# A change to a kernel

A Trainium2 kernel in Tile for eight cores. Each change is traced through the code before it is run; then its result is given, and at the end why.

## The inputs

From the reference program:

~~~python
kernel_name = 'mk_sandwich_d1_jaxref_r4_050e3d'
_drawn_inputs = setup_float32
def setup_float32(seed: int=0):
    np.random.seed(seed)
    _w = jnp.asarray
    def _L0_attn_setup():
        import jax, jax.numpy as jnp
        import numpy as np
        H = 1024
        D = H // 4
        key = jax.random.key(0)
        k1, k2, k3, k4, k5 = jax.random.split(key, 5)
        x = jax.random.normal(k1, (4, 1024, H), dtype=jnp.float32)
        s_in = 1.0 / np.sqrt(H)
        Wqkv = jax.random.normal(k2, (H, 3 * D), dtype=jnp.float32) * s_in
        bqkv = jax.random.normal(k3, (3 * D,), dtype=jnp.float32) * 0.01
        Wo = jax.random.normal(k4, (D, H), dtype=jnp.float32) * (1.0 / np.sqrt(D))
        bo = jax.random.normal(k5, (H,), dtype=jnp.float32) * 0.01
        return {'x': x, 'Wqkv': Wqkv, 'bqkv': bqkv, 'Wo': Wo, 'bo': bo}
    _L0_attn_in = _L0_attn_setup()
    def _L0_ffn_setup():
        import jax, jax.numpy as jnp
        import numpy as np
        D = 1024
        F = 2752
        B, S = (4, 512)
        key = jax.random.key(0)
        k_x, k_g, k_u, k_d = jax.random.split(key, 4)
        scale = 0.02
        return {'x': jax.random.normal(k_x, (B, S, D), dtype=jnp.float32), 'W_gate': jax.random.normal(k_g, (F, D), dtype=jnp.float32) * scale, 'W_up': jax.random.normal(k_u, (F, D), dtype=jnp.float32) * scale, 'W_down': jax.random.normal(k_d, (D, F), dtype=jnp.float32) * scale}
    _L0_ffn_in = _L0_ffn_setup()
    _d = {'L0_attn_x': _L0_attn_in['x'], 'L0_attn_Wqkv': _L0_attn_in['Wqkv'], 'L0_attn_bqkv': _L0_attn_in['bqkv'], 'L0_attn_Wo': _L0_attn_in['Wo'], 'L0_attn_bo': _L0_attn_in['bo'], 'L0_ffn_W_gate': _L0_ffn_in['W_gate'], 'L0_ffn_W_up': _L0_ffn_in['W_up'], 'L0_ffn_W_down': _L0_ffn_in['W_down']}
    _x0 = _d['L0_attn_x']
    _d['L0_attn_x'] = jax.random.normal(jax.random.fold_in(jax.random.key(0), 1), (1, 2048, 1024), dtype=_x0.dtype)
    del _x0
    return _d
def setup_float32(seed=0):
    import zlib
    import numpy as np
    out = dict(_drawn_inputs(seed))
    spreads = {}
    factors = {}
    for name, (base, spread) in spreads.items():
        noise = np.random.default_rng([zlib.crc32(name.encode()), seed]).standard_normal(out[name].shape)
        drawn = base * np.exp(spread * noise) if base else spread * noise
        out[name] = jnp.asarray(drawn.astype(out[name].dtype))
    for name, factor in factors.items():
        out[name] = (out[name] * factor).astype(out[name].dtype)
    return out
def setup_inputs():
    return {k: jnp.asarray(v).astype(jnp.bfloat16) for k, v in setup_float32(0).items()}
~~~

## The kernel

This version passes the check below.

~~~python
import contextlib
from concourse import mybir
from concourse.libnrt import get_dma_mask_from_physical, logical_to_physical_core_id
from concourse.libnrt import PhysicalAddress
from concourse.masks import make_identity
BF = mybir.dt.bfloat16
F32 = mybir.dt.float32
ACT = mybir.ActivationFunctionType
ALU = mybir.AluOpType
AX = mybir.AxisListType
CORES = ("core_a", "core_b", "hbm")
GROUP = [list(range(8))]
P = 128
NT = 22
CH = [0, 8, 14, 22]
D1 = 11
EPS = 1e-5
OUT_ENGINES = 8
def input_shard_spec():
    return {
        "L0_attn_x": (None, CORES, None),
        "L0_ffn_W_gate": (None, CORES),
        "L0_ffn_W_up": (None, CORES),
        "L0_ffn_W_down": (CORES, None),
    }
def route_to_first(arm):
    first = arm.logical - arm.logical % 8
    dst = logical_to_physical_core_id(first, arm.node_id_4 & 1, trn_type="TRN2")
    mask = get_dma_mask_from_physical(arm.pa.phys, dst)
    taken = [e for e in range(16) if mask >> e & 1][-OUT_ENGINES:]
    assert len(taken) == OUT_ENGINES
    pa = PhysicalAddress.from_phys(dst, node_id=arm.node_id_4)
    return pa, sum(1 << e for e in taken)
def kernel(tc, ins, outs):
    nc = tc.nc
    out = outs[0]
    x_in = ins["L0_attn_x"]
    wqkv_in, bqkv_in = ins["L0_attn_Wqkv"], ins["L0_attn_bqkv"]
    wo_in, bo_in = ins["L0_attn_Wo"], ins["L0_attn_bo"]
    wg_in, wu_in, wd_in = ins["L0_ffn_W_gate"], ins["L0_ffn_W_up"], ins["L0_ffn_W_down"]
    ET = mybir.EngineType
    def after(inst, earlier, why):
        tc.add_manual_dep(inst.ins, earlier.ins.name,
                          mybir.DependencyInfo(mybir.DependencyClass.Sync, mybir.DependencyReason.DATA), reason=why)
    es = contextlib.ExitStack()
    with es:
        keep = es.enter_context(tc.sbuf_pool(name="keep", bufs=1))
        natp = es.enter_context(tc.sbuf_pool(name="natp", bufs=1))
        ps_s = es.enter_context(tc.psum_pool(name="ps_s", bufs=4))
        ps_t = es.enter_context(tc.psum_pool(name="ps_t", bufs=2))
        ps_a = es.enter_context(tc.psum_pool(name="ps_a", bufs=2))
        ev_g = keep.tile([P, 8, 2752], BF, name="ev_g")
        ev_u = keep.tile([P, 8, 2752], BF, name="ev_u")
        ev_d = keep.tile([P, 8, NT, P], BF, name="ev_d")
        ev_k = keep.tile([P, 8, 2, 256], BF, name="ev_k")
        ev_v = keep.tile([P, 8, 2, 256], BF, name="ev_v")
        wt1 = keep.tile([P, 2, D1 * P], BF, name="wt1")
        wt2 = keep.tile([P, 2, D1 * P], BF, name="wt2")
        nat2 = keep.tile([P, NT * P], BF, name="nat2")
        xb = keep.tile([P, 2, 1024], BF, name="xb")
        qt = keep.tile([P, 2, 256], BF, name="qt")
        vst = keep.tile([P, 2, 256], BF, name="vst")
        bo2 = keep.tile([2, 1024], BF, name="bo2")
        bv = keep.tile([P, 256], BF, name="bv")
        bqk_b = keep.tile([P, 4], BF, name="bqk_b")
        bqk = keep.tile([P, 4], F32, name="bqk")
        ident = keep.tile([P, P], BF, name="ident")
        mhalf = keep.tile([P, 1], F32, name="mhalf")
        stats = keep.tile([P, 2, 12], F32, name="stats")
        mv = keep.tile([P, 2, 3, 2], F32, name="mv")
        rs = keep.tile([P, 2, 3, 1], F32, name="rs")
        mx = keep.tile([P, 2, 7], F32, name="mx")
        sm = keep.tile([P, 2, 8], F32, name="sm")
        hl = keep.tile([P, 2, 2], BF, name="hl")
        cv = keep.tile([P, 2, 4], F32, name="cv")
        wo = natp.tile([P, 2, 1024], BF, tag="wo", name="wo")
        nat0 = natp.tile([P, NT * P], BF, tag="n0", name="nat0")
        nat1 = natp.tile([P, NT * P], BF, tag="n1", name="nat1")
        xn = wt2[:, :, 0:1024]
        es.enter_context(tc.manual_schedule(engines={ET.PE, ET.Activation, ET.DVE, ET.Pool, ET.SP}))
        def flat(ap):
            return ap.rearrange("p a b -> p (a b)")
        def load_nat(dst, src, c, at=0):
            j0, j1 = CH[c], min(CH[c + 1], 21)
            done = nc.sync.dma_start(out=dst[:, (j0 - at) * P:(j1 - at) * P].rearrange("p (j d) -> p j d", j=j1 - j0),
                                     in_=src[0:2688, :].rearrange("(p j) d -> p j d", j=21)[:, j0:j1, :])
            if c == 2:
                nc.sync.dma_start(out=dst[0:64, (21 - at) * P:(22 - at) * P], in_=src[2688:2752, :])
            return done
        def ln_half(t, h, src, eps=None):
            nc.vector.bn_stats(stats[:, t, 6 * h:6 * h + 6], src)
            if h == 1 and eps is None:
                nc.vector.tensor_scalar_add(stats[:, t, 2:3], stats[:, t, 2:3], 1024.0 * EPS)
            elif h == 1:
                nc.vector.tensor_tensor(out=stats[:, t, 2:3], in0=stats[:, t, 2:3], in1=eps, op=ALU.add)
        def inv_sqrt(dst, src):
            nc.gpsimd.tensor_tensor(out=dst, in0=src, in1=mhalf[:], op=ALU.pow)
        def ln_finish(t, i):
            nc.vector.bn_aggr(mv[:, t, i, :], stats[:, t, :])
            inv_sqrt(rs[:, t, i, :], mv[:, t, i, 1:2])
        def transpose8(dst, src_blocks, copies, pool=ps_t, tag="pt"):
            n = len(src_blocks) // len(copies)
            pt = pool.tile([P, 8, P], BF, tag=tag, name="pt")
            for j, s in enumerate(src_blocks):
                nc.tensor.transpose(pt[:, j, :], s, ident[:])
            for i, copy in enumerate(copies):
                copy(dst[:, i * n:(i + 1) * n, :], pt[:, i * n:(i + 1) * n, :])
        coll = tc.collective(
            replica_groups=GROUP, shared_outs=[ev_k[:], ev_v[:], ev_g[:], ev_u[:], ev_d[:]], sems=12)
        def bcast(i, dst, src):
            inc = cc.remote_dma_broadcast_einops(dst, src, remote_sem=cc.sems[i], repeat="R p f -> S p R f")
            cc.wait_inc(cc.sems[i], inc, acquire=[dst])
        with tc.sbuf_pool(name="early", bufs=1) as ep:
            wqkv = ep.tile([P, 8, 768], BF, name="wqkv")
            xnT = ep.tile([P, 8, 256], BF, name="xnT")
            kst = ep.tile([P, 2, 256], BF, name="kst")
            wq_src = wqkv_in.rearrange("(k p) f -> p k f", p=P)
            def load_w(c):
                nc.sync.dma_start(out=wqkv[:, :, c * 256:(c + 1) * 256], in_=wq_src[:, :, c * 256:(c + 1) * 256])
            for t in range(2):
                for eng, hs in ((nc.sync, slice(0, 512)), (nc.scalar, slice(512, 1024))):
                    eng.dma_start(out=xb[:, t, hs], in_=x_in[0, t * P:(t + 1) * P, hs])
            load_nat(nat0, wg_in, 0)
            load_nat(nat1, wu_in, 0)
            load_w(1)
            load_w(0)
            load_w(2)
            load_nat(nat0, wg_in, 1)
            wo_load = nc.sync.dma_start(out=wo[:], in_=wo_in.rearrange("(k p) c -> p k c", p=P))
            load_nat(nat1, wu_in, 1)
            nc.scalar.dma_start(out=bqk_b[:], in_=bqkv_in[0:512].rearrange("(k p) -> p k", p=P))
            nc.scalar.dma_start(out=bv[:], in_=bqkv_in[512:768].unsqueeze(0).broadcast_to([P, 256]))
            nc.scalar.dma_start(out=bo2[:], in_=bo_in[:].unsqueeze(0).broadcast_to([2, 1024]))
            nc.vector.memset(kst[:], 0.0)
            warm = ps_s.tile([P, 512], F32, tag="s", name="warm")
            def warm_up(n):
                for i in range(n):
                    nc.tensor.matmul(warm[:], lhsT=kst[:, 0, 0:P], rhs=flat(kst[:]), start=True, stop=True)
            warm_up(9)
            make_identity(nc, ident[:])
            nc.gpsimd.memset(mhalf[:], -0.5)
            cc = coll.__enter__()
            def gu_part(slot, natt, c, copy, pool=ps_t, tag="pt", at=0):
                lo, hi = CH[c], CH[c + 1]
                for j0 in range(lo, hi, 8):
                    j1 = min(j0 + 8, hi)
                    pt = pool.tile([P, 8, P], BF, tag=tag, name="pt")
                    for j in range(j0, j1):
                        if j < 21:
                            nc.tensor.transpose(pt[:, j - j0, :], natt[:, (j - at) * P:(j - at + 1) * P], ident[:])
                        else:
                            nc.tensor.transpose(pt[:, j - j0, 0:64], natt[0:64, (j - at) * P:(j - at + 1) * P],
                                                ident[0:64, 0:64])
                    n = min(j1 * P, 2752) - j0 * P
                    done = copy(slot[:, (j0 - lo) * P:(j0 - lo) * P + n], flat(pt[:])[:, 0:n])
                return done
            def gu_send(slot, sem, ev, c):
                lo, hi = CH[c], CH[c + 1]
                w = min(hi * P, 2752) - lo * P
                bcast(sem, ev[:, :, lo * P:lo * P + w], slot[:, 0:w])
            gu_part(wt1[:, 0, :], nat0, 0, nc.scalar.copy, ps_a, "acc")
            gu_part(wt1[:, 1, :], nat1, 0, nc.scalar.copy, ps_a, "acc")
            ln_half(0, 0, xb[:, 0, 0:512])
            ln_half(0, 1, xb[:, 0, 512:1024])
            ln_half(1, 0, xb[:, 1, 0:512])
            ln_finish(0, 0)
            ln_half(1, 1, xb[:, 1, 512:1024])
            ln_finish(1, 0)
            nc.gpsimd.tensor_copy(bqk[:], bqk_b[:])
            for t in range(2):
                nc.vector.tensor_scalar(out=xn[:, t, :], in0=xb[:, t, :], scalar1=mv[:, t, 0, 0:1],
                                        scalar2=rs[:, t, 0, :], op0=ALU.subtract, op1=ALU.mult)
            for t in range(2):
                transpose8(xnT[:, :, t * P:(t + 1) * P], [xn[:, t, k * P:(k + 1) * P] for k in range(8)],
                           [nc.vector.tensor_copy])
            for t in range(2):
                kps = ps_s.tile([P, 2, P], F32, tag="s", name="kps")
                for dh in range(2):
                    for k in range(8):
                        nc.tensor.matmul(kps[:, dh, :], lhsT=wqkv[:, k, 256 + dh * P:256 + (dh + 1) * P],
                                         rhs=xnT[:, k, t * P:(t + 1) * P], start=(k == 0), stop=(k == 7))
                for dh in range(2):
                    kdone = nc.scalar.activation(kst[:, t, dh * P:(dh + 1) * P], kps[:, dh, :], ACT.Identity,
                                                 bias=bqk[:, 2 + dh:3 + dh])
                bcast(t, ev_k[:, :, t, :], kst[:, t, :])
            after(wo_load, kdone, "K first")
            for dh in range(2):
                qps = ps_s.tile([P, 256], F32, tag="s", name="qps")
                for k in range(8):
                    nc.tensor.matmul(qps[:], lhsT=wqkv[:, k, dh * P:(dh + 1) * P],
                                     rhs=xnT[:, k, :], start=(k == 0), stop=(k == 7))
                nc.scalar.activation(qt[:, dh, :], qps[:], ACT.Identity, bias=bqk[:, dh:dh + 1])
            def value_rows(t):
                vps = ps_a.tile([P, 256], F32, tag="acc", name="vps")
                for k in range(8):
                    nc.tensor.matmul(vps[:], lhsT=xnT[:, k, t * P:(t + 1) * P],
                                     rhs=wqkv[:, k, 512:768], start=(k == 0), stop=(k == 7))
                nc.vector.tensor_tensor(out=vst[:, t, :], in0=vps[:], in1=bv[:], op=ALU.add)
                bcast(2 + t, ev_v[:, :, t, :], vst[:, t, :])
            value_rows(0)
            def one_bank():
                return ps_s.tile([P, 512], F32, tag="s", name="s")
            def scores(t, i):
                s = one_bank()
                for dh in range(2):
                    nc.tensor.matmul(s[:], lhsT=qt[:, dh, t * P:(t + 1) * P],
                                     rhs=ev_k[:, 2 * i:2 * i + 2, :, dh * P:(dh + 1) * P],
                                     start=(dh == 0), stop=(dh == 1))
                return s
            def row_max(t, i, s):
                nc.vector.reduce_max(mx[:, t, i:i + 1], s[:], axis=AX.X)
                if i == 1:
                    nc.vector.tensor_scalar(out=mx[:, t, 4:5], in0=mx[:, t, 0:1], scalar1=mx[:, t, 1:2],
                                            scalar2=-1.0 / 16.0, op0=ALU.max, op1=ALU.mult)
                elif i > 1:
                    nc.vector.scalar_tensor_tensor(out=mx[:, t, 8 - i:9 - i], in0=mx[:, t, i:i + 1], scalar=-1.0 / 16.0,
                                                   in1=mx[:, t, 4:5] if i == 2 else mx[:, t, 6:7],
                                                   op0=ALU.mult, op1=ALU.min)
            sA, prA, sB, prB = [], [], [], []
            for i in range(4):
                sA.append(scores(0, i))
                row_max(0, i, sA[i])
            value_rows(1)
            gu_send(wt1[:, 0, :], 4, ev_g, 0)
            gu_send(wt1[:, 1, :], 5, ev_u, 0)
        lp = es.enter_context(tc.sbuf_pool(name="late", bufs=1, reuse_waits="tile"))
        prT = lp.tile([P, 16, P], BF, tag="prT", name="prT")
        oT = lp.tile([P, 2, P], BF, name="oT")
        denT = lp.tile([2, P], BF, name="denT")
        att = [None, None]
        x2 = [None, None]
        def exps(t, c, s):
            pr = lp.tile([P, 1024], BF, tag="pr", bufs=2, name="pr")
            for b in range(2):
                i = 2 * c + b
                nc.scalar.activation(pr[:, b * 512:(b + 1) * 512], s[i][:], ACT.Exp, bias=mx[:, t, 4 + c:5 + c],
                                     scale=1.0 / 16.0, accum_out=sm[:, t, i:i + 1])
            return pr
        def rescale(t, pr):
            nc.vector.tensor_scalar_mul(pr[:], pr[:], sm[:, t, 4:5])
        def factor(t):
            nc.scalar.activation(sm[:, t, 4:5], mx[:, t, 4:5], ACT.Exp, bias=mx[:, t, 5:6], scale=-1.0)
        def filler(n, pool=ps_t, tag="pt"):
            pt = pool.tile([P, 512], F32, tag=tag, name="filler")
            for i in range(n):
                nc.tensor.matmul(pt[:], lhsT=qt[:, 0, 0:P], rhs=flat(qt[:]), start=True, stop=True)
        def prob_T(g, pr, copies, pool=ps_t, tag="pt"):
            transpose8(prT[:, 8 * g:8 * g + 8, :], [pr[:, j * P:(j + 1) * P] for j in range(8)], copies, pool, tag)
        def denominators(t):
            den, part = sm[:, t, 5:6], sm[:, t, 7:8]
            nc.vector.tensor_tensor(out=part, in0=sm[:, t, 2:3], in1=sm[:, t, 3:4], op=ALU.add)
            nc.vector.tensor_tensor(out=den, in0=sm[:, t, 0:1], in1=sm[:, t, 1:2], op=ALU.add)
            yield
            nc.vector.scalar_tensor_tensor(out=den, in0=den, scalar=sm[:, t, 4:5], in1=part,
                                           op0=ALU.mult, op1=ALU.add)
            yield
            nc.vector.tensor_copy(hl[:, t, 0:1], den)
            nc.vector.scalar_tensor_tensor(out=sm[:, t, 6:7], in0=den, scalar=1024.0 * EPS, in1=den,
                                           op0=ALU.mult, op1=ALU.mult)
            yield
            nc.vector.tensor_tensor(out=hl[:, t, 1:2], in0=den, in1=hl[:, t, 0:1], op=ALU.subtract)
            nc.vector.tensor_scalar_mul(part, sm[:, t, 6:7], -1.0 / 1024.0)
            yield
        def den_row(t, copy, pool=ps_t, tag="pt"):
            dps = pool.tile([P, P], F32, tag=tag, name="dps")
            nc.tensor.matmul(dps[0:2, :], lhsT=hl[:, t, :], rhs=ident[:], start=True, stop=True)
            copy(denT[:], dps[0:2, :])
        def values(ops, copies, first=0, between=None):
            for dh in range(2):
                for i in range(16):
                    kb = (first + i) % 16
                    if between is not None and dh == 1 and i == 12:
                        between()
                    nc.tensor.matmul(ops[dh], lhsT=ev_v[:, kb // 2, kb % 2, dh * P:(dh + 1) * P],
                                     rhs=prT[:, kb, :], start=(i == 0), stop=(i == 15))
            for dh in range(2):
                copies[dh](oT[:, dh, :], ops[dh])
        def project(z):
            for h in range(2):
                hs = slice(h * 512, (h + 1) * 512)
                nc.tensor.matmul(z[h], lhsT=denT[:], rhs=bo2[:, hs], start=True, stop=False)
                for dh in range(2):
                    nc.tensor.matmul(z[h], lhsT=oT[:, dh, :], rhs=wo[:, dh, hs], start=False, stop=(dh == 1))
            return z
        def norm_steps(t, z):
            x2[t] = lp.tile([P, 1024], F32, name=f"x2_{t}")
            r1, mean1 = rs[:, t, 1, :], mv[:, t, 1, 0:1]
            for h in range(2):
                ln_half(t, h, z[h], eps=sm[:, t, 6:7])
                yield "moments"
            ln_finish(t, 1)
            yield "normed"
            for h in range(2):
                hs = slice(h * 512, (h + 1) * 512)
                nc.vector.scalar_tensor_tensor(out=x2[t][:, hs], in0=z[h], scalar=mean1, in1=xb[:, t, hs],
                                               op0=ALU.subtract, op1=ALU.mult, accum_out=cv[:, t, h:h + 1])
                yield "products"
            nc.vector.tensor_scalar(out=cv[:, t, 2:3], in0=cv[:, t, 0:1], scalar1=cv[:, t, 1:2],
                                    scalar2=2.0 / 1024.0, op0=ALU.add, op1=ALU.mult)
            nc.vector.tensor_scalar_add(cv[:, t, 3:4], mv[:, t, 0, 1:2], 1.0)
            yield "cov"
            nc.vector.scalar_tensor_tensor(out=cv[:, t, 2:3], in0=r1, scalar=sm[:, t, 7:8], in1=cv[:, t, 2:3],
                                           op0=ALU.mult, op1=ALU.add)
            nc.vector.scalar_tensor_tensor(out=mv[:, t, 2, 0:1], in0=mean1, scalar=r1, in1=mv[:, t, 0, 0:1],
                                           op0=ALU.mult, op1=ALU.add)
            yield "small"
            nc.vector.scalar_tensor_tensor(out=mv[:, t, 2, 1:2], in0=cv[:, t, 2:3], scalar=r1, in1=cv[:, t, 3:4],
                                           op0=ALU.mult, op1=ALU.add)
            inv_sqrt(rs[:, t, 2, :], mv[:, t, 2, 1:2])
            for h in range(2):
                hs = slice(h * 512, (h + 1) * 512)
                nc.vector.scalar_tensor_tensor(out=x2[t][:, hs], in0=z[h], scalar=r1,
                                               in1=xb[:, t, hs], op0=ALU.mult, op1=ALU.add)
                yield "residual"
            xn2 = lp.tile([P, 1024], BF, tag="pr", bufs=2, name="xn2")
            nc.vector.tensor_scalar(out=xn2[:], in0=x2[t][:], scalar1=mv[:, t, 2, 0:1],
                                    scalar2=rs[:, t, 2, :], op0=ALU.subtract, op1=ALU.mult)
            yield "applied"
            if t == 0:
                att[0] = lp.tile([P, 8, P], BF, name="xn2T0")
            else:
                att[1] = n1b[:, CH[2] * P:CH[2] * P + 1024].rearrange("p (k r) -> p k r", k=8)
            transpose8(att[t][:, :, :], [xn2[:, k * P:(k + 1) * P] for k in range(8)],
                       [nc.vector.tensor_copy, nc.scalar.copy])
            nc.vector.tensor_scalar(out=mx[:, t, 0:1], in0=mv[:, t, 1, 0:1], scalar1=rs[:, t, 1, :],
                                    scalar2=-1.0, op0=ALU.mult, op1=ALU.mult)
            yield "transposed"
            nc.scalar.activation(x2[t][:], x2[t][:], ACT.Identity, bias=mx[:, t, 0:1])
            yield "shifted"
        prA.append(exps(0, 0, sA))
        factor(0)
        prA.append(exps(0, 1, sA))
        filler(3)
        for i in range(2):
            sB.append(scores(1, i))
        rescale(0, prA[0])
        for g in range(2):
            prob_T(g, prA[g], [nc.vector.tensor_copy])
        for i in range(2, 4):
            sB.append(scores(1, i))
        den0, den1 = denominators(0), denominators(1)
        next(den0)
        row_max(1, 0, sB[0])
        next(den0)
        row_max(1, 1, sB[1])
        next(den0)
        next(den0)
        values([ps_a.tile([P, P], F32, tag="acc", name="ops")[:] for _ in range(2)],
               [nc.scalar.copy, nc.vector.tensor_copy], between=lambda: den_row(0, nc.vector.tensor_copy))
        prB.append(exps(1, 0, sB))
        row_max(1, 2, sB[2])
        zA = project([ps_t.tile([P, 512], F32, tag="pt", name="z")[:] for _ in range(2)])
        chain0, chain1 = norm_steps(0, zA), None
        row_max(1, 3, sB[3])
        factor(1)
        prB.append(exps(1, 1, sB))
        def run(chain, to):
            while next(chain, to) != to:
                pass
        run(chain0, "normed")
        def evac_later(*args):
            pending.append(args)
        pending = []
        gu_part(wt2[:, 0, :], nat0, 1, evac_later, ps_s, "s")
        prob_T(1, prB[1], [nc.scalar.copy], ps_a, "acc")
        rescale(1, prB[0])
        prob_T(0, prB[0], [nc.scalar.copy], ps_a, "acc")
        nc.scalar.copy(*pending.pop())
        gu_send(wt2[:, 0, :], 6, ev_g, 1)
        next(den1)
        run(chain0, "products")
        next(den1)
        run(chain0, "products")
        next(den1)
        run(chain0, "cov")
        next(den1)
        run(chain0, "residual")
        gu_part(wt2[:, 1, :], nat1, 1, evac_later, ps_a, "acc")
        opsB = [one_bank()[:, 0:P] for _ in range(2)]
        values(opsB, [nc.scalar.copy, nc.scalar.copy], first=8)
        nc.scalar.copy(*pending.pop())
        den_row(1, nc.scalar.copy, ps_a, "acc")
        run(chain0, "transposed")
        zB = project([one_bank()[:] for _ in range(2)])
        chain1 = norm_steps(1, zB)
        last = natp.tile([P, 2, 1024], BF, tag="wo", name="last")
        natc = [last[:, i, :] for i in range(2)]
        load_nat(natc[0], wg_in, 2, at=CH[2])
        load_nat(natc[1], wu_in, 2, at=CH[2])
        nc.sync.dma_start(out=nat2[:, 0:2752], in_=wd_in[:, :])
        gu_send(wt2[:, 1, :], 7, ev_u, 1)
        ht = natp.tile([P, NT * P], BF, tag="n0", name="ht")
        n1b = natp.tile([P, NT * P], BF, tag="n1", name="n1b")
        def hid(t, j):
            return n1b[:, j * P:(j + 1) * P] if t == 1 and j < CH[2] else ht[:, j * P:(j + 1) * P]
        def gate_up(t, jp):
            gu = ps_a.tile([P, 4, P], F32, tag="acc", name="gu")
            for q, ev in ((0, ev_g), (2, ev_u)):
                for jj in range(2):
                    j = jp + jj
                    f0 = min(j * P, 2752 - P)
                    for k in range(8):
                        nc.tensor.matmul(gu[:, q + jj, :], lhsT=ev[:, k, f0:f0 + P],
                                         rhs=att[t][:, k, :], start=(k == 0), stop=(k == 7))
            th = lp.tile([P, 2, P], F32, tag="th", bufs=2, name="th")
            src = n1b if t == 1 and jp < CH[2] else ht
            dst = src[:, jp * P:(jp + 2) * P].rearrange("p (a b) -> p a b", b=P)
            nc.scalar.activation(th[:], gu[:, 0:2, :], ACT.Tanh, scale=0.5)
            nc.vector.scalar_tensor_tensor(out=th[:], in0=th[:], scalar=1.0, in1=gu[:, 0:2, :],
                                           op0=ALU.add, op1=ALU.mult)
            nc.vector.tensor_tensor(out=dst, in0=th[:], in1=gu[:, 2:4, :], op=ALU.mult)
        def d_part(c):
            lo, hi = (0, D1) if c == 0 else (D1, NT)
            if c == 1:
                nc.vector.memset(wt2[0:64, c, 10 * P:11 * P], 0.0)
            for j0 in range(lo, hi, 8):
                j1 = min(j0 + 8, hi)
                pt = ps_t.tile([P, 8, P], BF, tag="pt", name="pt")
                for j in range(j0, j1):
                    if j < 21:
                        src = nat2[:, 0:2688].rearrange("d (p j) -> d j p", j=21)[:, j, :]
                        nc.tensor.transpose(pt[:, j - j0, :], src, ident[:])
                    else:
                        nc.tensor.transpose(pt[:, j - j0, :], nat2[:, 2624:2752], ident[:])
                full = min(j1, 21) - j0
                nc.scalar.mul(wt2[:, c, (j0 - lo) * P:(j0 - lo + full) * P], flat(pt[:, 0:full, :]), 0.5)
                if j1 == NT:
                    nc.scalar.mul(wt2[64:P, c, 10 * P:11 * P], pt[64:P, full, :], 0.5)
            bcast(10 + c, ev_d[:, :, lo:hi, :].rearrange("p r t d -> p r (t d)"), wt2[:, c, :])
        def down(t):
            y = []
            for h in range(2):
                y.append(ps_s.tile([P, 512], F32, tag="s", name="y"))
                for j in range(NT):
                    nc.tensor.matmul(y[h][:], lhsT=hid(t, j),
                                     rhs=ev_d[:, 4 * h:4 * h + 4, j, :], start=(j == 0), stop=(j == NT - 1))
                ln_half(t, h, y[h][:])
            return y
        def finish_steps(t, y):
            ln_finish(t, 0)
            zy = lp.tile([P, 1024], F32, tag="prT", name="zy")
            nc.vector.tensor_scalar_mul(mx[:, t, 1:2], mv[:, t, 0, 0:1], -1.0)
            quarters = [slice(q * 256, (q + 1) * 256) for q in range(4)]
            for qs in quarters[:2]:
                nc.vector.tensor_scalar(out=zy[:, qs], in0=y[0][:, qs], scalar1=mv[:, t, 0, 0:1], scalar2=None,
                                        op0=ALU.subtract)
            nc.scalar.activation(zy[:, 512:1024], y[1][:], ACT.Identity, bias=mx[:, t, 1:2])
            yield
            yo = lp.tile([P, 1024], BF, tag="pr", bufs=2, name="yo")
            orow = out[0].rearrange("(r t p) d -> t p r d", r=8, t=2)[t]
            for qs in quarters:
                nc.vector.scalar_tensor_tensor(out=yo[:, qs], in0=zy[:, qs], scalar=rs[:, t, 0, :],
                                               in1=x2[t][:, qs], op0=ALU.mult, op1=ALU.add)
            lands = [ev_k[:, :, 0, :], ev_k[:, :, 1, :], ev_v[:, :, 0, :], ev_v[:, :, 1, :]]
            parts = [(0, 0, 64), (0, 64, P), (1, 0, P), (2, 0, P), (3, 0, P)]
            with tc.collective(replica_groups=GROUP, shared_outs=[ev_k[:], ev_v[:]], sems=len(parts),
                               alternate_barrier_sems=True) as co:
                for arm in tc.SwitchCoreId([ET.Pool], n=256):
                    pa, mask = route_to_first(arm)
                    rank = arm.logical % 8
                    for i, (q, p0, p1) in enumerate(parts):
                        co.remote_dma(lands[q][p0:p1, rank], yo[p0:p1, quarters[q]], remote_sem=co.sems[i],
                                      pid=pa.pnc, routing_id=pa.rid, dma_engine_mask=mask)
                    if rank == 0:
                        for i, (q, p0, p1) in enumerate(parts):
                            co.wait_inc(co.sems[i], 8 * OUT_ENGINES, acquire=[lands[q][p0:p1]])
            for q, p0, p1 in parts:
                nc.sync.dma_start(out=orow[p0:p1, :, quarters[q]], in_=lands[q][p0:p1])
            yield
        def gate_up_chunk(t, c, between=()):
            between = list(between)
            for jp in range(CH[c], CH[c + 1], 2):
                gate_up(t, jp)
                if between:
                    between.pop(0)()
            for rest in between:
                rest()
        def steps(chain, n):
            def go():
                for _ in range(n):
                    next(chain, None)
            return go
        def both(a, b):
            def go():
                a()
                b()
            return go
        def third_g():
            gu_part(wt1[:, 0, :], natc[0], 2, nc.scalar.copy, at=CH[2])
            gu_send(wt1[:, 0, :], 8, ev_g, 2)
        def third_u():
            gu_part(wt1[:, 1, :], natc[1], 2, nc.scalar.copy, at=CH[2])
            gu_send(wt1[:, 1, :], 9, ev_u, 2)
        gate_up_chunk(0, 0, [steps(chain1, 2)] * 4)
        gate_up_chunk(0, 1, [steps(chain1, 2), third_g, both(steps(chain1, 1), third_u)])
        gate_up_chunk(1, 0, [both(steps(chain0, 9), steps(chain1, 9)), lambda: d_part(0), lambda: d_part(1)])
        gate_up_chunk(1, 1)
        coll.__exit__(None, None, None)
        gate_up_chunk(0, 2)
        fin0 = finish_steps(0, down(0))
        next(fin0)
        gate_up_chunk(1, 2, [steps(fin0, 1), steps(fin0, 9)])
        for _ in finish_steps(1, down(1)):
            pass
~~~

## The check

Each version is built for the chip and then run in the instruction-level simulator with its race detector on. The run must end, and the outputs must be finite and agree with the reference within bounds. A version can fail by a data race, a semaphore race, a deadlock, NaN or inf, wrong values, a read of memory that it has not written, or a refusal by the build. The simulator fills memory that was never written with NaN and refuses most reads of bytes that still belong to an earlier tile. Tile gives a tile its slot at its first write; tiles of one tag take their slots in the order in which the code first writes them, while other ready work may be reordered; a deadlock over slots is found when the kernel is built.

## Change 1, to the kernel above

~~~diff
--- before.py
+++ after.py
@@ -15,6 +15,7 @@
 CH = [0, 8, 14, 22]
 D1 = 11
 EPS = 1e-5
+STEPS = [(0, 64, 2), (64, 32, 1), (96, 32, 1)]
 OUT_ENGINES = 8
 def input_shard_spec():
     return {
@@ -59,9 +60,9 @@
         nat2 = keep.tile([P, NT * P], BF, name="nat2")
         xb = keep.tile([P, 2, 1024], BF, name="xb")
         qt = keep.tile([P, 2, 256], BF, name="qt")
-        vst = keep.tile([P, 2, 256], BF, name="vst")
+        vst = keep.tile([P, 2, 256], BF, tag="vst", name="vst")
         bo2 = keep.tile([2, 1024], BF, name="bo2")
-        bv = keep.tile([P, 256], BF, name="bv")
+        bv = keep.tile([P, 256], BF, tag="bv", name="bv")
         bqk_b = keep.tile([P, 4], BF, name="bqk_b")
         bqk = keep.tile([P, 4], F32, name="bqk")
         ident = keep.tile([P, P], BF, name="ident")
@@ -132,6 +133,7 @@
             nc.scalar.dma_start(out=bv[:], in_=bqkv_in[512:768].unsqueeze(0).broadcast_to([P, 256]))
             nc.scalar.dma_start(out=bo2[:], in_=bo_in[:].unsqueeze(0).broadcast_to([2, 1024]))
             nc.vector.memset(kst[:], 0.0)
+            nc.vector.memset(wt1[:, :, CH[1] * P:], 0.0)
             warm = ps_s.tile([P, 512], F32, tag="s", name="warm")
             def warm_up(n):
                 for i in range(n):
@@ -389,6 +391,15 @@
         load_nat(natc[1], wu_in, 2, at=CH[2])
         nc.sync.dma_start(out=nat2[:, 0:2752], in_=wd_in[:, :])
         gu_send(wt2[:, 1, :], 7, ev_u, 1)
+        folds = {64: keep.tile([P, P], F32, tag="bv", name="fold"), 32: None}
+        tail = keep.tile([P, P + 32], F32, tag="vst", name="tail")
+        folds[32] = tail[:, 0:P]
+        for rows, fold in folds.items():
+            same = fold[:].rearrange("p (b c) -> p b c", c=rows)
+            for g in range(P // rows):
+                ps = slice(g * rows, (g + 1) * rows)
+                nc.gpsimd.tensor_scalar_mul(same[ps], ident[ps, ps].unsqueeze(1).broadcast_to([rows, P // rows, rows]),
+                                            1.0 / 1024.0)
         ht = natp.tile([P, NT * P], BF, tag="n0", name="ht")
         n1b = natp.tile([P, NT * P], BF, tag="n1", name="n1b")
         def hid(t, j):
@@ -436,37 +447,100 @@
                                      rhs=ev_d[:, 4 * h:4 * h + 4, j, :], start=(j == 0), stop=(j == NT - 1))
                 ln_half(t, h, y[h][:])
             return y
-        def finish_steps(t, y):
-            ln_finish(t, 0)
-            zy = lp.tile([P, 1024], F32, tag="prT", name="zy")
-            nc.vector.tensor_scalar_mul(mx[:, t, 1:2], mv[:, t, 0, 0:1], -1.0)
-            quarters = [slice(q * 256, (q + 1) * 256) for q in range(4)]
-            for qs in quarters[:2]:
-                nc.vector.tensor_scalar(out=zy[:, qs], in0=y[0][:, qs], scalar1=mv[:, t, 0, 0:1], scalar2=None,
-                                        op0=ALU.subtract)
-            nc.scalar.activation(zy[:, 512:1024], y[1][:], ACT.Identity, bias=mx[:, t, 1:2])
+        lands = [ev_k[:, :, 0, :], ev_k[:, :, 1, :], ev_v[:, :, 0, :], ev_v[:, :, 1, :]]
+        lands_b = [flat(wt1[:])[:, 0:2048], flat(wt2[:])[:, 0:2048], nat2[:, 0:2048], flat(xb[:])]
+        lands_b = [land.rearrange("p (r c) -> p r c", r=8) for land in lands_b]
+        zy = lp.tile([P, 4, 256], F32, tag="prT", name="zy")
+        def to_first(co, sem, land, src):
+            for arm in tc.SwitchCoreId([ET.Pool], n=256):
+                pa, mask = route_to_first(arm)
+                rank = arm.logical % 8
+                co.remote_dma(land[:, rank], src, remote_sem=sem, pid=pa.pnc, routing_id=pa.rid, dma_engine_mask=mask)
+                if rank == 0:
+                    co.wait_inc(sem, 8 * OUT_ENGINES, acquire=[land])
+        out_coll = tc.collective(replica_groups=GROUP, shared_outs=[ev_k[:], ev_v[:], wt1[:], wt2[:], nat2[:], xb[:]],
+                                 sems=8, alternate_barrier_sems=True)
+        def finish_steps(y):
+            ln_finish(0, 0)
+            nc.vector.tensor_scalar_mul(mx[:, 0, 1:2], mv[:, 0, 0, 0:1], -1.0)
+            yield
+            for q in range(4):
+                nc.scalar.activation(zy[:, q, :], y[q // 2][:, (q % 2) * 256:(q % 2 + 1) * 256], ACT.Identity,
+                                     bias=mx[:, 0, 1:2])
             yield
             yo = lp.tile([P, 1024], BF, tag="pr", bufs=2, name="yo")
-            orow = out[0].rearrange("(r t p) d -> t p r d", r=8, t=2)[t]
-            for qs in quarters:
-                nc.vector.scalar_tensor_tensor(out=yo[:, qs], in0=zy[:, qs], scalar=rs[:, t, 0, :],
-                                               in1=x2[t][:, qs], op0=ALU.mult, op1=ALU.add)
-            lands = [ev_k[:, :, 0, :], ev_k[:, :, 1, :], ev_v[:, :, 0, :], ev_v[:, :, 1, :]]
-            parts = [(0, 0, 64), (0, 64, P), (1, 0, P), (2, 0, P), (3, 0, P)]
-            with tc.collective(replica_groups=GROUP, shared_outs=[ev_k[:], ev_v[:]], sems=len(parts),
-                               alternate_barrier_sems=True) as co:
-                for arm in tc.SwitchCoreId([ET.Pool], n=256):
-                    pa, mask = route_to_first(arm)
-                    rank = arm.logical % 8
-                    for i, (q, p0, p1) in enumerate(parts):
-                        co.remote_dma(lands[q][p0:p1, rank], yo[p0:p1, quarters[q]], remote_sem=co.sems[i],
-                                      pid=pa.pnc, routing_id=pa.rid, dma_engine_mask=mask)
-                    if rank == 0:
-                        for i, (q, p0, p1) in enumerate(parts):
-                            co.wait_inc(co.sems[i], 8 * OUT_ENGINES, acquire=[lands[q][p0:p1]])
-            for q, p0, p1 in parts:
-                nc.sync.dma_start(out=orow[p0:p1, :, quarters[q]], in_=lands[q][p0:p1])
-            yield
+            orow = out[0].rearrange("(r t p) d -> t p r d", r=8, t=2)[0]
+            for q in range(4):
+                qs = slice(q * 256, (q + 1) * 256)
+                nc.vector.scalar_tensor_tensor(out=yo[:, qs], in0=zy[:, q, :], scalar=rs[:, 0, 0, :],
+                                               in1=x2[0][:, qs], op0=ALU.mult, op1=ALU.add)
+                if q % 2:
+                    yield
+            for q in range(4):
+                to_first(co, co.sems[q], lands[q], yo[:, q * 256:(q + 1) * 256])
+            for q in range(4):
+                nc.sync.dma_start(out=orow[:, :, q * 256:(q + 1) * 256], in_=lands[q])
+            yield
+        def residual_in_steps():
+            x2s = natp.tile([P, 1024], F32, tag="wo", name="x2s")
+            for i, (r0, n, _) in enumerate(STEPS):
+                w, at = n * 8, r0 * 8
+                for g in range(P // n):
+                    nc.sync.dma_start(out=x2s[g * n:(g + 1) * n, at:at + w], in_=x2[1][r0:r0 + n, g * w:(g + 1) * w])
+            return x2s
+        def down_in_steps(x2s):
+            yo = lp.tile([P, 1024], BF, tag="pr", bufs=2, name="yo")
+            orow = out[0].rearrange("(k t r) c -> t r k c", k=8, t=2)[1]
+            sent = iter(range(4))
+            def multiply(step, y, j0, j1):
+                r0, n, _ = STEPS[step]
+                w = n * 8
+                for j in range(j0, j1):
+                    for g in range(P // n):
+                        lo = g * w // P
+                        nc.tensor.matmul(y[g * n:(g + 1) * n, 0:w], lhsT=hid(1, j)[:, r0:r0 + n],
+                                         rhs=ev_d[:, lo:lo + w // P, j, :], start=(j == 0), stop=(j == NT - 1),
+                                         tile_position=(0, g * n))
+            def moments(step, y):
+                at, w = STEPS[step][0] * 8, STEPS[step][1] * 8
+                m = tail[:, P + 8 * step:P + 8 * step + 8]
+                nc.scalar.activation(yo[:, at:at + w], y[:, 0:w], ACT.Square, accum_out=m[:, 1:2])
+                nc.vector.reduce_sum(m[:, 0:1], y[:, 0:w], axis=AX.X)
+            def norm(step, y):
+                r0, n, sends = STEPS[step]
+                at, w = r0 * 8, n * 8
+                m = tail[:, P + 8 * step:P + 8 * step + 8]
+                f = ps_t.tile([P, 2], F32, tag="pt", name="f")
+                nc.tensor.matmul(f[:], lhsT=folds[n][:], rhs=m[:, 0:2], start=True, stop=True)
+                minus, var, r = (m[:, i:i + 1] for i in (2, 3, 4))
+                nc.vector.tensor_scalar_mul(minus, f[:, 0:1], -1.0)
+                nc.vector.scalar_tensor_tensor(out=var, in0=minus, scalar=f[:, 0:1], in1=f[:, 1:2],
+                                               op0=ALU.mult, op1=ALU.add)
+                nc.vector.tensor_scalar(out=var, in0=var, scalar1=EPS, scalar2=EPS, op0=ALU.add, op1=ALU.max)
+                inv_sqrt(r, var)
+                z = flat(zy[:])[:, at:at + w]
+                nc.vector.tensor_scalar(out=z, in0=y[:, 0:w], scalar1=minus, scalar2=None, op0=ALU.add)
+                nc.vector.scalar_tensor_tensor(out=yo[:, at:at + w], in0=z, scalar=r, in1=x2s[:, at:at + w],
+                                               op0=ALU.mult, op1=ALU.add)
+                for c in range(0, w, 256):
+                    i = next(sent)
+                    to_first(co, co.sems[4 + i], lands_b[i], yo[:, at + c:at + c + 256])
+                    for g in range(P // n):
+                        eng = nc.sync if g % 2 == 0 else nc.scalar
+                        eng.dma_start(out=orow[r0:r0 + n, :, g * w + c:g * w + c + 256],
+                                      in_=lands_b[i][g * n:(g + 1) * n])
+            last = None
+            for step in range(len(STEPS)):
+                y = ps_s.tile([P, 512], F32, tag="s", name="y")
+                if last is not None:
+                    multiply(step, y, 0, 10)
+                    norm(step - 1, last)
+                    multiply(step, y, 10, NT)
+                else:
+                    multiply(step, y, 0, NT)
+                moments(step, y)
+                last = y
+            norm(len(STEPS) - 1, last)
         def gate_up_chunk(t, c, between=()):
             between = list(between)
             for jp in range(CH[c], CH[c + 1], 2):
@@ -497,8 +571,10 @@
         gate_up_chunk(1, 1)
         coll.__exit__(None, None, None)
         gate_up_chunk(0, 2)
-        fin0 = finish_steps(0, down(0))
+        x2s = residual_in_steps()
+        co = out_coll.__enter__()
+        fin0 = finish_steps(down(0))
         next(fin0)
-        gate_up_chunk(1, 2, [steps(fin0, 1), steps(fin0, 9)])
-        for _ in finish_steps(1, down(1)):
-            pass
+        gate_up_chunk(1, 2, [steps(fin0, 1), steps(fin0, 1), steps(fin0, 9)])
+        down_in_steps(x2s)
+        out_coll.__exit__(None, None, None)
~~~

### Trace

1. Hunks in order.
   - `STEPS`: rows 0–63, 64–95 and 96–127 of the second row tile.
   - `vst` and `bv` gain explicit tags in `keep` (one slot each).
   - A memset covers `wt1[:, :, 1024:]`.
   - `fold` (tag `bv`), `tail` (tag `vst`) and their fill run on GpSimd.
   - `lands_b` lies over `wt1`, `wt2`, `nat2` and `xb`. One `zy` replaces two, `to_first` is new, and one `out_coll` with 8 semaphores replaces two of 5.
   - `finish_steps` serves tile 0 only.
   - `residual_in_steps` and `down_in_steps` (column-tiled matmuls, sums by a matmul) serve tile 1.
   - The tail calls are reordered.

2. Reused slots. `bv` is 256 bf16 = 512 B and `fold` is 128 fp32 = 512 B. `vst` is 1024 B and `tail` is 160 fp32 = 640 B. `x2s` is 4096 B in tag `wo`, as are `wo` and `last`. `zy` is 4096 B in tag `prT`, equal to `prT`. No tag grows.
   The last reader of `bv` is `value_rows(1)`, and the last readers of `vst` are sends 2 and 3. Could waiting for those sends inside the open `coll` hang Pool? `third_g` rewrites `wt1[:, 0, :]` after send 4 while the same collective is open, so a source can be reused there once its send has finished. No later instruction has to run first.

3. Fold contents. `same[p, b, c]` receives `ident[ps, ps]` repeated over `b`, times 1/1024. For rows=64 there are g=0,1 (partitions 0–63, 64–127). For rows=32 there are g=0..3. Each fill covers all 128 columns of its partitions, so `fold[p, m]` = 1/1024 where p and m agree modulo rows. `folds[32]` is set before the loop reads it. Input and output both lie in SBUF, legal for GpSimd.

4. Tile 1 matmuls. Step 0: n=64, w=512, g=0,1, `lo` = 0, 4, four blocks each. Steps 1 and 2: n=32, w=256, g=0..3, `lo` = 0, 2, 4, 6, two blocks each. Output column is block·128+d, matching the `4 * h` indexing of `down`. `lhsT` is [128, n], output partitions are `g*n` onward, and `tile_position=(0, g * n)` matches that start.
   Does one group's `start` destroy another's sum in the shared bank? The Trainium skill's PSUM page gives the zero region as the bank times the quadrants written. The groups hold whole separate quadrants (0–1 and 2–3, or one each), so they are independent. The same page permits different column tiles in one bank at once; the row tile is the same for all. A row of 512 fp32 is exactly one bank.

5. Statistics. `moments` writes the sum of squares to `m[:, 1:2]` on ACT and the sum to `m[:, 0:1]` on DVE. Both read one bank, and Tile serialises two engines there. `f = fold.T @ m[:, 0:2]` gives mean and mean square on each partition of the row. `minus` = −mean, then `var` = minus·mean + mean square. Are there two PSUM tensors in that instruction? `in0=minus` is SBUF, `in1=f[:, 1:2]` is PSUM, and the other PSUM operand is a pointer scalar, which does not count. EPS is added and the result floored at EPS, so `pow` with −0.5 is finite. `tail` columns reach 128+16+4 = 148 of 160, and every one read is written earlier in its step.

6. Residual layout. `x2s[g*n + r, at + c] = x2[1][r0 + r, g*w + c]`. For step 1: `at`=512, w=256, g=3 takes columns 768–1023. The three steps fill columns 0–511, 512–767 and 768–1023. Is `x2[1]` final by then? `norm_steps` has 12 yields. Chunk (0,0) takes 8, chunk (0,1) takes 3, and `steps(chain1, 9)` in chunk (1,0) drains it through the `Identity` shift. The copies come later in program order. The slot's former tile `last` is read only by `third_g` and `third_u`, also earlier.

7. PSUM slots. Tag `s` has four: two for `down(0)`, then three step tiles. The fifth needs the first `y`, whose readers `zy[:, q, :]` are drained during `gate_up_chunk(1, 2, ...)`. `f` rotates through the two `pt` slots, with its readers immediately after. `yo` of tile 1 takes the second `pr` slot, previously the second `xn2`, already transposed.

8. Tile 0 generator. `next(fin0)` stops after `minus`. The calls 1, 1, 9 then run the four `zy` quarters, the first two `yo` quarters, and the rest including the sends. Three hooks fit in the four trips jp=14..20. When tile 1 later writes `zy`, tile 0's reads of it are tracked by Tile. `ht` blocks 14–21 are rewritten by `gate_up(1, ...)` only after `down(0)` was issued, as before.

9. Sends. Tile 0 uses semaphores 0–3; `next(sent)` gives 0, 1 in step 0, then 2, then 3, so semaphores 4–7. Each semaphore is used once, with 8 cores times 8 engines = 64, equal to `8 * OUT_ENGINES`. No two waits share increments.
   On the first core, Pool now waits within each `to_first`. Could that close a cycle? The other cores' sends need only the collective's entry and local data, never a later action of the first core. Output DMAs on ACT may hold its next `moments`, but their wait too rests on sends that advance independently.

10. Landing buffers. Could a remote write reach the first core while it still uses them? Last local uses: `wt1` in sends 8 and 9, `wt2` in sends 10 and 11, `nat2` in the `d_part` transposes, `xb` in the drained `chain1`. All precede `out_coll.__enter__()`, and all four are named in `shared_outs`. The builder's entry handshake is not printed; the old collectives protected `ev_k` and `ev_v` by the same list.
    Output DMAs are also issued on cores with no arrivals, so those bytes must have been written. The `wt1` view spans 2048 columns: slot 0 columns 0–1407 and slot 1 columns 0–639. Chunk 0 writes 0–1023 of each, and the new memset writes 1024–1407. `wt2` is filled by `d_part`, both memset and copies; `nat2` and `xb` by loads. No unwritten byte remains.

11. Output mapping. `yo[g*n + r, at + c]` goes to row r0+r, column `g * w + c`, matching `orow[r0:r0 + n, :, ...]` with source `lands_b[i][g*n:(g+1)*n]`, shape [n, 8, 256] on both sides. Step 0 covers c=0 and 256 for g=0, 1, all 1024 columns; steps 1 and 2 cover 4×256. Tiles 0 and 1 write disjoint rows. Scratch `Square` values in `yo` are overwritten before each send.

12. Weighing. No step follows a fault through. The riskiest new access is the remote landing in `wt1`, `wt2`, `nat2` and `xb`; it is closed by `shared_outs=[ev_k[:], ev_v[:], wt1[:], wt2[:], nat2[:], xb[:]]` and by the early memset for cores without arrivals. The residual doubt lies in the unprinted collective entry. The version is expected to pass.

Verdict before the run: it passes the check (chance of passing: 77 in 100).

### Result

The version passed the check.

## Why change 1 passed

A near version read memory that it had not written, or went out of bounds:

~~~text
concourse.bass_interp.WorkerFailure: Worker process crashed during simulation: 2 (exit code 1), 3 (exit code 1), 4 (exit code 1), 5 (exit code 1), 6 (exit code 1), 7 (exit code 1), 8 (exit code 1)
Worker 2 raised RuntimeError: Attempt to read data for sbuf tensor wt1_114 (id: 11) accessed memory that's partially uninitialized
(The other workers' errors are in this exception's `raised`, and on stderr.)
~~~

From that version to this one:

~~~diff
--- before.py
+++ after.py
@@ -134,4 +134,5 @@
             nc.scalar.dma_start(out=bo2[:], in_=bo_in[:].unsqueeze(0).broadcast_to([2, 1024]))
             nc.vector.memset(kst[:], 0.0)
+            nc.vector.memset(wt1[:, :, CH[1] * P:], 0.0)
             warm = ps_s.tile([P, 512], F32, tag="s", name="warm")
             def warm_up(n):
~~~

The place most easily broken is the landing area laid over `wt1`. `lands_b[0]` is `flat(wt1[:])[:, 0:2048]`, and every core issues the output DMAs that read `lands_b[i]`, though only the first core receives data there. On the other cores each byte must have a local writer.

A slot of `wt1` is 1408 columns wide, so the view takes columns 0–1407 of slot 0 and 0–639 of slot 1. `gu_part` on chunk 0 writes 1024 columns of each slot and on chunk 2 writes 960. Columns 1024–1407 of slot 0 therefore have no writer except `nc.vector.memset(wt1[:, :, CH[1] * P:], 0.0)`.

The near version lacks exactly that line. Workers 2 to 8 crashed, and the printed error, worker 2's, reports `wt1_114` "partially uninitialized"; the errors of the others are not shown. Worker 1 is missing from the list; it is likely the core where the arrivals fill the area. The message does not name the reading instruction; likely it is the output DMA from `lands_b[0]`.

The rule, that unwritten memory may as a rule not be read, comes from the check and the message. `wt2`, `nat2` and `xb` are fully written over their 2048 columns.

On a chip. No chip run of this version is shown, and a pass in the simulator leaves that open.

The trace in hindsight. The forecast was right. Step 10 decided it: it counts the 2048-column view, finds 1024–1407 of `wt1` and names the memset that fills them, which is what the near run tests.

Step 9 is false in "Pool now waits within each `to_first`": `co.wait_inc` without `block_collective=True` executes nothing and holds no engine; it declares a count, and later accesses of `land` wait for it. On the other cores the join pads the count to the largest over the arms, 64, so the output DMAs pass there too.

The pass settles step 10's doubt about the unprinted collective entry for the simulator; step 2's slot reuse inside the open `coll` also held. Step 2 rested on analogy with `third_g`.

To carry over. When a kept buffer becomes a landing area that every core reads out but only one core receives into, count its columns and find an earlier writer for each on the cores without arrivals.
